# A scan layer, cross-attention and top-1 routed experts with shared expert

A Trainium2 kernel in raw Bass, and a series of changes to it. Each change is traced through the code, then its result is given.

The program runs in stages, each a block with its own instruction queue per engine. `before_attention` runs the input scan, then the output projection, normalisations and the key and value projections through a shared slot schedule. `attention` walks four chunks of queries and four head pairs, `route_and_share` computes the shared expert and scatters tokens by expert, and `experts` runs the routed tiles. Matmul results land in PSUM banks that the scalar and vector engines empty, often as a rounded high part and a low remainder. Semaphores order the queues and the DMAs, and closing waits keep DMAs from outliving the tiles they use.

## The inputs

The reference program's inputs, by name, type and shape:

~~~text
x: float32 [1, 2048, 256]
ctx_1024: float32 [1, 1601, 256]
L0_attn_W_in: float32 [256, 256]
L0_attn_b_in: float32 [256]
L0_attn_log_A: float32 [16, 16]
L0_attn_B_p: float32 [16, 16]
L0_attn_C_p: float32 [16, 16]
L0_attn_W_out: float32 [256, 256]
L0_attn_b_out: float32 [256]
L0_attn_gamma: float32 [256]
L0_attn_beta: float32 [256]
L0_xattn_Wq: float32 [256, 512]
L0_xattn_Wk: float32 [256, 512]
L0_xattn_Wv: float32 [256, 512]
L0_xattn_Wo: float32 [512, 256]
L0_xattn_bo: float32 [256]
L0_ffn_router_w: float32 [16, 256]
L0_ffn_gate_up_proj: float32 [16, 256, 512]
L0_ffn_down_proj: float32 [16, 256, 256]
L0_ffn_shared_gate_w: float32 [1024, 256]
L0_ffn_shared_up_w: float32 [1024, 256]
L0_ffn_shared_down_w: float32 [256, 1024]
~~~

## The kernel

This version passes the check below. Parts that the changes do not touch are left out, as marked.

~~~python
from contextlib import ExitStack
import concourse.bass as bass
from concourse import mybir
F32 = mybir.dt.float32
F32R = mybir.dt.float32r
I32 = mybir.dt.int32
ALU = mybir.AluOpType
ACT = mybir.ActivationFunctionType
AX = mybir.AxisListType
P = 128
S, D = 2048, 256
TILES = S // P
DK = D // P
KEYS = 1601
KEYS_PAD = 1602
KT = (KEYS + P - 1) // P
LAST = KEYS - (KT - 1) * P
HEADS, DH = 8, 64
HID = HEADS * DH
PAIRS = HEADS // 2
QC = 512
CHUNKS = S // QC
QT = QC // P
EPS = 1e-5
TILE_U = 2 * QT
KC = [(0, 402), (402, 400), (802, 400), (1202, 400)]
def before_attention(nc, io, mem):
    K1, K2, V, ident = mem["K1"], mem["K2"], mem["V"], mem["ident"]
    with ExitStack() as ctx:
        def sb(name, shape, dt=F32):
            return ctx.enter_context(nc.sbuf_tensor(name, shape, dt))
        def sem(name):
            return ctx.enter_context(nc.semaphore(name))
# ... lines 34 to 55 left out
        banks = [ctx.enter_context(nc.psum_tensor(f"bank_a{i}", [P, 512], F32)) for i in range(8)]
        d_x = [sem(f"d_xT{c}") for c in range(4)]
        d_win, d_rows = sem("d_win"), sem("d_rows")
        d_ident = sem("d_ident")
        d_ctx, d_wv = sem("d_ctx"), sem("d_wv")
        d_xring = [sem(f"d_xring{i}") for i in range(2)]
        d_dup, d_dup0 = sem("d_dup"), sem("d_dup0")
        d_x1 = sem("d_x1")
        d_x1T = [sem(f"d_x1T{i}") for i in range(2)]
        prep = sem("prep")
        a_exp = sem("a_exp")
        p_in, a_u, v_scan = sem("p_in"), sem("a_u"), sem("v_scan")
        p_out, v_z = sem("p_out"), sem("v_z")
        v_link = sem("v_link")
        v_mv1, v_mv2 = sem("v_mv1"), sem("v_mv2")
# ... lines 71 to 76 left out
        v_shift2, a_x1 = sem("v_shift2"), sem("a_x1")
        p_q0, a_q0, v_q0 = sem("p_q0"), sem("a_q0"), sem("v_q0")
        p_mx0, v_mx0, v_nm0 = sem("p_mx0"), sem("v_mx0"), sem("v_nm0")
        G = TILES // 4
        kunits = [(p, j) for p in range(PAIRS) for j in range(len(KC))]
        kv = ([("k", n) for n in range(4)] + [("v", n) for n in range(8)] + [("k", n) for n in range(4, 8)]
              + [u for n in range(8, KT) for u in (("k", n), ("v", n))] + [("k", n) for n in range(KT, 16)])
        PIECES = TILE_U * len(KC)
        THREE_FROM = 22
        def slots(out=None, key=None, val=None, norm_b=None, shifts=None, norm_c=None, tr=None, query=None, piece=None,
                  low=None):
            def do(f, n, end):
                if f and 0 <= n < end:
                    f(n)
            pieces = iter(range(PIECES))
            for t in range(len(kv) + 4):
                do(out, t, TILES)
                do(norm_b, t - 5, TILES)
                if t % 4 == 1:
                    do(shifts, (t - 9) // 4, G)
                do(norm_c, t - 10, TILES)
                do(tr, t - 12, TILES)
                if t == 16:
                    do(query, 0, 1)
                if t > 16:
                    do(piece, next(pieces, -1), PIECES)
                if t < len(kv):
                    kind, u = kv[t]
                    do(key if kind == "k" else val, u, 16)
                if t > 16:
                    do(piece, next(pieces, -1), PIECES)
                if t < len(kv) and kv[t][0] == "k":
                    do(low, kv[t][1], 16)
                if t >= THREE_FROM:
                    do(piece, next(pieces, -1), PIECES)
        block = ctx.enter_context(nc.Block())
        @block.sync
        def _(sp):
            sp.dma_start(w_in[:], io["w_inT"].rearrange("(k p) n -> p k n", p=P)).then_inc(d_win, 16)
            sp.dma_start(cols[:], io["cols"]).then_inc(d_win, 16)
            for c in range(4):
# ... lines 118 to 129 left out
            load_x(1)
            sp.dma_start(ident[:], io["ident"]).then_inc(d_ident, 16)
            sp.dma_start(wq0[:], io["wq"].rearrange("(k p) n -> p k n", p=P)[:, :, 0:P]).then_inc(d_ident, 16)
            def repeat_keys(p):
                sp.wait_ge(a_khi, 2 * len(KC) * (p + 1))
                for h in (2 * p, 2 * p + 1):
                    sp.dma_start(K1[DH:P, h, :].bitcast(F32), K1[0:DH, h, :].bitcast(F32)
                                 ).then_inc(d_dup if p else d_dup0, 16)
            def store_x1b(g):
                sp.wait_ge(g_x1b, g + 1)
                sp.dma_start(io["x1b"].rearrange("(t p) n -> p t n", p=P)[:, 4 * g:4 * g + 4, :],
                             z[:, 4 * g:4 * g + 4, :]).then_inc(d_x1, 16)
            repeat_keys(0)
            for g in (2, 3):
                sp.wait_ge(v_b, 4 * (g - 1))
                load_x(g)
            store_x1b(0)
            repeat_keys(1)
            for g in range(1, G):
                store_x1b(g)
            repeat_keys(2)
            repeat_keys(3)
            sp.wait_ge(d_x1, 16 * G)
            sp.wait_ge(d_dup, 16 * (HEADS - 2))
        @block.gpsimd
        def _(pool):
            pool.memset(mhalf[:], -0.5).then_inc(g_const, 1)
            pool.wait_ge(g_const, 1)
            pool.memset(K2[DH:DH + 1, :, :].bitcast(F32), 1.0).then_inc(g_const, 1)
            pool.wait_ge(g_const, 2)
# ... lines 160 to 189 left out
        def _(act):
# ... lines 191 to 209 left out
            def transposed(t):
# ... lines 211 to 215 left out
                if t >= QT + 2:
                    act.wait_ge(d_x1T[t % 2], 16 * ((t - QT) // 2))
                act.activation(x1Tb[:, t % 2], banks[t % 2][:, 0:D].rearrange("p (k n) -> p k n", k=DK),
                               ACT.Copy).then_inc(a_t, 1)
                act.wait_ge(a_t, t + 1)
                act.dma_start(io["x1T"].rearrange("(k p) n -> p k n", p=P)[:, :, t * P:(t + 1) * P],
                              x1Tb[:, t % 2]).then_inc(d_x1T[t % 2], 16)
            def norm_c(t):
                if t % 4 == 0:
                    act.wait_ge(v_shift2, t // 4 + 1)
                act.activation(z[:, t], z[:, t], ACT.Identity, bias=shift[:, t:t + 1], scale=rstd[:, 1, t:t + 1]
                               ).then_inc(a_x1, 1)
            def query_high(_):
                act.wait_ge(p_q0, 1)
                for h in range(2):
                    act.activation(Q1[0:DH, h], banks[2][DH * h:DH * h + DH, :], ACT.Copy).then_inc(a_q0, 1)
            slots(key=key_high, val=value, norm_c=norm_c, tr=transposed, query=query_high)
            act.wait_ge(d_x1T[0], 16 * (TILES - QT) // 2)
            act.wait_ge(d_x1T[1], 16 * (TILES - QT) // 2)
        @block.vector
        def _(dve):
            links = [0]
            def link(ins):
                links[0] += 1
                ins.then_inc(v_link, 1)
# ... lines 241 to 243 left out
            dve.tensor_tensor(bB[:], cols[:, 0], cols[:, 2], ALU.mult).then_inc(prep, 1)
            dve.tensor_scalar(decay[:, 1], decay[:, 0], 1.0, None, ALU.add).then_inc(prep, 1)
            dve.wait_ge(prep, 2)
            dve.reciprocal(decay[:, 2], decay[:, 1]).then_inc(prep, 1)
            dve.wait_ge(d_rows, 80)
            for k in range(DK):
                dve.tensor_scalar(w_out[:, k], w_out[:, k], cols[:, 3, k:k + 1], None, ALU.mult).then_inc(prep, 1)
            dve.wait_ge(prep, 3)
            for n in range(8):
# ... lines 253 to 257 left out
                dve.tensor_tensor_scan(u, decay[:, 2, e:e + 1].to_broadcast([P, 512]), u,
                                       state[:, e, c * 512 - 1:c * 512] if c else 0.0,
                                       ALU.mult, ALU.add).then_inc(v_scan, 1)
            def key_low(n):
                p, j = kunits[n]
                k0, kn = KC[j]
                dve.wait_ge(a_khi, 2 * (n + 1))
                for h in range(2):
                    dve.tensor_tensor(K2[0:DH, 2 * p + h, k0:k0 + kn], banks[4 + n % 2][DH * h:DH * h + DH, 0:kn],
                                      K1[0:DH, 2 * p + h, k0:k0 + kn].bitcast(F32), ALU.subtract).then_inc(v_klo, 1)
            def norm_a(t):
                if t == 0:
                    dve.wait_ge(d_rows, 80)
# ... lines 271 to 274 left out
                dve.bn_aggr(mv[:, 0, t], stats[:, t % 4, 0, :]).then_inc(v_mv1, 1)
            def norm_b(t):
                if t % 4 == 0:
                    dve.wait_ge(g_rstd1, t // 4 + 1)
# ... lines 279 to 284 left out
                dve.bn_aggr(mv[:, 1, t], stats[:, t % 4, 1, :]).then_inc(v_mv2, 1)
            def shifts(g):
                dve.wait_ge(g_rstd2, g + 1)
                tiles = slice(4 * g, 4 * g + 4)
                dve.scalar_tensor_tensor(shift[:, tiles], mv[:, 1, tiles, 0], -1.0, rstd[:, 1, tiles], ALU.mult, ALU.mult
                                         ).then_inc(v_shift2, 1)
            def query_low(_):
                for h in range(2):
                    dve.wait_ge(a_q0, h + 1)
                    dve.tensor_tensor(Q1[DH:P, h], banks[2][DH * h:DH * h + DH, :], Q1[0:DH, h].bitcast(F32), ALU.subtract
                                      ).then_inc(v_q0, 1)
            def piece_maximum(n):
                dve.wait_ge(p_mx0, n + 1)
                u, j = n // len(KC), n % len(KC)
                dve.tensor_reduce(mxp[:, 0, u, j:j + 1], banks[2 + (n + 1) % 2][:, 0:KC[j][1]], AX.X, ALU.max
                                  ).then_inc(v_mx0, 1)
            slots(out=norm_a, low=key_low, norm_b=norm_b, shifts=shifts, query=query_low, piece=piece_maximum)
            dve.wait_ge(v_mx0, PIECES)
            dve.tensor_reduce(nm[:, 0], mxp[:, 0], AX.X, ALU.max, negate=True).then_inc(v_nm0, 1)
            dve.wait_ge(v_nm0, 1)
        @block.tensor
        def _(pe):
            for n in range(8):
# ... lines 308 to 319 left out
            def out_proj(t):
# ... lines 321 to 326 left out
                mm.then_inc(p_out, 1)
            def key(n):
                p, j = kunits[n]
                k0, kn = KC[j]
# ... lines 331 to 337 left out
                mm.then_inc(p_k, 1)
            def val(n):
                rows_n = P if n < KT - 1 else LAST
                if n == 0:
# ... lines 342 to 348 left out
            def transpose(t):
                if t == 0:
                    pe.wait_ge(d_ident, 32)
                pe.wait_ge(a_x1, t + 1)
                if t >= 2:
                    pe.wait_ge(a_t, t - 1)
                for k in range(DK):
                    mm = pe.transpose(banks[t % 2][:, k * P:(k + 1) * P], z[:, t, k * P:(k + 1) * P], ident[:])
                mm.then_inc(p_t, 1)
            def query(_):
                pe.wait_ge(a_t, QT)
                pe.wait_ge(v_z, TILES)
                for k in range(DK):
                    mm = pe.matmul(banks[2][:], wq0[:, k, :], x1T[:, k, :], start=(k == 0), stop=(k == DK - 1))
                mm.then_inc(p_q0, 1)
            def piece(n):
                u, j = n // len(KC), n % len(KC)
                h, i = u // QT, u % QT
# ... lines 367 to 375 left out
STEP_MX = 1 + 2 * QT * len(KC)
CHUNK_MISC = 2 * PAIRS + 2
G_ADDS = KT - 1
DIVS = 8
LAST_V = (3, 5, 7, 9, 11, 12)
SEED = 1
DIVIDE_AFTER = (2, 4, 6, 9, 12, 15, 18, 21)
OUTPUT_AT = (9, 11)
RESIDUAL_AFTER = [3 * (t - 1) for t in OUTPUT_AT]
RING = 4
def attention(nc, io, mem):
    K1, K2, V, ident = mem["K1"], mem["K2"], mem["V"], mem["ident"]
    x1T, mxp, nm = mem["x1T"], mem["mxp"], mem["nm"]
    with ExitStack() as ctx:
        def sb(name, shape, dt=F32):
            return ctx.enter_context(nc.sbuf_tensor(name, shape, dt))
        def sem(name):
            return ctx.enter_context(nc.semaphore(name))
# ... lines 394 to 412 left out
        st = [ctx.enter_context(nc.psum_tensor(f"st{i}", [P, 2 * QC], F32)) for i in range(2)]
        av = ctx.enter_context(nc.psum_tensor("av", [P, QC], F32))
        misc = ctx.enter_context(nc.psum_tensor("misc", [P, QC], F32))
        mx = [ctx.enter_context(nc.psum_tensor(f"mx{i}", [P, QC], F32)) for i in range(2)]
# ... lines 417 to 432 left out
        def rows_of(t):
            return P if t < KT - 1 else LAST
        def max_use(c, p):
            return c * CHUNK_MISC + (2 * p + 2 if p else 0)
# ... lines 437 to 440 left out
        LAST_SUM_USE = CHUNKS * CHUNK_MISC
# ... lines 442 to 445 left out
        def _(sp):
            def queries(F, par, n):
                sp.wait_ge(a_hi, (F + 1) * 2)
                sp.sem_inc(s_free, 1)
                if n:
                    sp.wait_ge(p_qk, SEED + (F - 1) * KT)
                sp.sem_inc(s_free, 1)
                sp.dma_start(Q2[0:DH, par].bitcast(F32), Q1[par][0:DH].bitcast(F32)).then_inc(d_q2[par], 16)
# ... lines 454 to 459 left out
            def store(c):
                sp.wait_ge(v_x2, (c + 1) * QT)
                sp.sem_inc(s_free, 1)
                sp.dma_start(io["x2"].rearrange("(t p) n -> p t n", p=P)[:, bass.ds(c * QT, QT), :], x1[:]).then_inc(d_x2, 16)
                sp.sem_inc(s_free, 1)
            def chunk(c, first, last):
                for p in range(PAIRS):
                    F = c * PAIRS + (p + 1)
                    maxima(c * PAIRS + p, p % 2)
                    if not (last and p == PAIRS - 1):
                        queries(F, parity(p), True)
                    if p == PAIRS - 2 and not last:
                        sp.wait_ge(p_q, (c + 1) * PAIRS)
                        sp.sem_inc(s_free, 1)
                        sp.sem_inc(s_free, 1)
                        sp.dma_start(x1T[:], io["x1T"].rearrange("(k p) n -> p k n", p=P)[:, :, bass.ds((c + 1) * QC, QC)]
                                     ).then_inc(d_x1Tc, 16)
                    if p == 1 and not first:
                        store(c - 1)
                        sp.wait_ge(d_x2, c * 16)
                        sp.sem_inc(s_free, 1)
                        sp.dma_start(x1[:], io["x1b"].rearrange("(t p) n -> p t n", p=P)[:, bass.ds(c * QT, QT), :]
                                     ).then_inc(d_x1c, 16)
            queries(0, 0, False)
            sp.dma_start(wq[:], io["wq"].rearrange("(k p) n -> p k n", p=P)).then_inc(d_wq, 16)
            sp.dma_start(wo[:], io["wo"].rearrange("(k p) n -> p k n", p=P)).then_inc(d_wo, 16)
            sp.dma_start(x1[:], io["x1b"].rearrange("(t p) n -> p t n", p=P)[:, 0:QT, :]).then_inc(d_x1c, 16)
            chunk(0, True, False)
            with sp.Fori(1, CHUNKS - 1) as c:
                chunk(c, False, False)
            chunk(CHUNKS - 1, False, True)
            sp.wait_ge(p_qk, SEED + (CHUNKS * PAIRS - 1) * KT)
            for c in range(CHUNKS - 1):
                sp.dma_start(mem["x2"][:, c * QT:(c + 1) * QT], io["x2"].rearrange("(t p) n -> p t n", p=P)[:, c * QT:(c + 1) * QT, :]
# ... lines 494 to 497 left out
        def _(pool):
            pool.sem_inc(g_add, G_ADDS)
            pool.memset(ones[:], 1.0).then_inc(g_ones, 1)
            pool.wait_ge(g_ones, 1)
            pool.memset(mhalf3[:], -0.5).then_inc(g_ones, 1)
            pool.wait_ge(g_ones, 2)
            pool.memset(eps3[:], EPS).then_inc(g_ones, 1)
            pool.wait_ge(g_ones, 3)
            def inverse(c):
                pool.wait_ge(v_mv3, (c + 1) * QT)
                pool.tensor_tensor(ve3[:], mv3[:, :, 1], eps3[:], ALU.add).then_inc(g_link3, 1)
                pool.wait_ge(g_link3, c + 1)
                pool.tensor_tensor(rstd3[:], ve3[:], mhalf3[:], ALU.pow).then_inc(g_rs3, 1)
                pool.wait_ge(g_rs3, c + 1)
            def chunk(c, first, last):
                for p in range(PAIRS):
                    shared = LAST_V if last and p == PAIRS - 1 else ()
                    for n, t in enumerate(t for t in range(1, KT) if t not in shared):
                        if p == 0 and t == KT - 1 and not first:
                            inverse(c - 1)
                        r = rows_of(t)
                        pool.wait_ge(a_probs, (c * PAIRS + p) * KT + (2 + t + 1))
                        if n == 0:
                            pool.wait_ge(p_sum, SEED + c * PAIRS + p)
                            so_far = probs[:, (p * KT) % RING]
                        else:
                            so_far = accG
                            pool.wait_ge(g_add, (c * PAIRS + p) * G_ADDS + (G_ADDS + n))
                        pool.tensor_tensor(accG[0:r], so_far[0:r], probs[0:r, (p * KT + t) % RING], ALU.add).then_inc(g_add, 1)
            chunk(0, True, False)
            with pool.Fori(1, CHUNKS - 1) as c:
                chunk(c, False, False)
            chunk(CHUNKS - 1, False, True)
        @block.scalar
        def _(act):
# ... lines 533 to 560 left out
            def chunk(c, first, last):
                for p in range(PAIRS):
                    ahead = not (last and p == PAIRS - 1)
                    F = c * PAIRS + (p + 1)
                    if ahead:
                        q_high(F, parity(p), 0, True)
                        q_high(F, parity(p), 1, True)
                    if p > 0:
                        copy_av(c, p - 1)
                    elif not first:
                        copy_av(c - 1, PAIRS - 1)
                    for t in range(KT):
                        exp(c, p, t)
# ... lines 574 to 580 left out
        def _(dve):
# ... lines 582 to 638 left out
            def chunk(c, first, last):
                for p in range(PAIRS):
                    ahead = not (last and p == PAIRS - 1)
                    F = c * PAIRS + (p + 1)
# ... lines 643 to 684 left out
        def _(pe):
# ... lines 686 to 690 left out
            def q_proj(pair, par):
                for k in range(DK):
                    mm = pe.matmul(mx[par][:], wq[:, k, pair * P:(pair + 1) * P], x1T[:, k, :],
                                   start=(k == 0), stop=(k == DK - 1))
                mm.then_inc(p_q, 1)
# ... lines 696 to 733 left out
            def sums(c, p, use, shared=False):
                S0 = c * PAIRS + p
                parts = [accG]
                if shared:
                    parts.append(accL)
                    pe.wait_ge(v_add, len(LAST_V))
                    pe.wait_ge(g_add, CHUNKS * PAIRS * G_ADDS + G_ADDS - len(LAST_V))
                else:
                    pe.wait_ge(g_add, (S0 + 2) * G_ADDS)
# ... lines 743 to 770 left out
            def chunk(c, first, last):
                for p in range(PAIRS):
# ... lines 773 to 782 left out
                    max_transpose(c, p)
                    scores_1(c, p, 1)
                    if ahead:
                        pe.wait_ge(v_mx, use - 1)
                        if first and p == 0:
                            pe.wait_ge(d_wq, 16)
                        if pair == 0:
                            pe.wait_ge(d_x1Tc, (c + 1) * 16)
                        q_proj(pair, par)
                    if before:
                        values(*before, KT - 1)
                    scores_2(c, p, 0)
                    scores_2(c, p, 1)
# ... lines 796 to 816 left out
EXPERTS, FE = 16, 256
SF = 1024
FK = SF // P
ETILES = TILES + EXPERTS - 1
GRID_REV, GRID_THR, GRID_J, GRID_ID = 0, EXPERTS, EXPERTS + TILES, EXPERTS + TILES + ETILES
GRID = GRID_ID + TILES
ROW = D + 1
ZT = 4
def route_and_share(nc, io, mem):
    x2, pos, te, ident = mem["x2"], mem["pos"], mem["te"], mem["ident"]
    w_gate_up, w_down = mem["w_gate_up"], mem["w_down"]
    with ExitStack() as ctx:
        def sb(name, shape, dt=F32):
            return ctx.enter_context(nc.sbuf_tensor(name, shape, dt))
        def sem(name):
            return ctx.enter_context(nc.semaphore(name))
# ... lines 833 to 862 left out
        bt = [ctx.enter_context(nc.psum_tensor(f"bt{i}", [P, 512], F32)) for i in range(2)]
        bg = [ctx.enter_context(nc.psum_tensor(f"bg{i}", [P, 512], F32)) for i in range(2)]
        bu = [ctx.enter_context(nc.psum_tensor(f"bu{i}", [P, 512], F32)) for i in range(2)]
        br = ctx.enter_context(nc.psum_tensor("br", [P, 512], F32))
        bp = ctx.enter_context(nc.psum_tensor("bp", [P, 512], F32))
# ... lines 868 to 875 left out
        a_sc, v_oh, p_px, v_pos, v_score, g_x2s = (sem("a_sc"), sem("v_oh"), sem("p_px"), sem("v_pos"),
                                                   sem("v_score"), sem("g_x2s"))
        a_whi, v_wlo, v_xlo = sem("a_whi"), sem("v_wlo"), sem("v_xlo")
        p_gu, a_silu, v_h, p_dn, v_base = sem("p_gu"), sem("a_silu"), sem("v_h"), sem("p_dn"), sem("v_base")
        LOGITS_AT = {0: 0, 2: 1, 4: 2, 6: 3}
        lgT = work[0:EXPERTS, :, :, :].rearrange("p a t n -> p (a t n)")
        def bank_of(t):
            return (bt[0], bt[1], br, bp)[t] if t < QT else bt[t % 2]
        def tiles_at(f):
            return [t for t in (QT + 2 * f, QT + 2 * f + 1) if t < TILES]
        block = ctx.enter_context(nc.Block())
        @block.sync
        def _(sp):
            sp.dma_start(wr[:], io["routerT"].rearrange("(k p) n -> p k n", p=P)).then_inc(d_r, 16)
            sp.dma_start(grid[:], io["grid"]).then_inc(d_r, 16)
            sp.dma_start(upper[:], io["upper"]).then_inc(d_r, 16)
            sp.dma_start(wd[:], io["s_downT"].rearrange("(k p) n -> p k n", p=P)).then_inc(d_wd, 16)
            sp.wait_ge(g_zero, 1)
            for t in range(0, ETILES, ZT):
                n = min(ZT, ETILES - t)
                sp.dma_start(io["sorted_x"].rearrange("(t p) n -> p t n", p=P)[:, t:t + n, :],
                             zero[:].unsqueeze(1).to_broadcast([P, n, ROW])
                             ).then_inc(d_zero, 16)
            def load_gate_up(e):
                sp.dma_start(w_gate_up[:, e * DK:(e + 4) * DK, :],
                             io["gate_up"].rearrange("e (k p) n -> p (e k) n", p=P)[:, e * DK:(e + 4) * DK, :]
                             ).then_inc(mem["d_experts"], 16)
            for e in range(4, EXPERTS, 4):
                load_gate_up(e)
            down_rows = io["down"].rearrange("e (k p) n -> p (e k) n", p=P)
            sp.dma_start(w_down[:, 0:EXPERTS, :], down_rows[:, 0:EXPERTS, :]).then_inc(mem["d_experts"], 16)
            sp.wait_ge(v_wlo, 2 * FK)
            load_gate_up(0)
            sp.wait_ge(d_zero, 16 * ((ETILES + ZT - 1) // ZT))
            sp.wait_ge(d_scatter, 16 * TILES)
            sp.wait_ge(p_gu, CHUNKS * FK)
            for r in range(UNROLL):
                sp.dma_start(mem["xs"][:, r], io["sorted_x"].rearrange("(t p) n -> p t n", p=P)[:, r, :]
                             ).then_inc(mem["d_xs"][r], 16)
            sp.dma_start(w_down[:, EXPERTS:2 * EXPERTS, :], down_rows[:, EXPERTS:2 * EXPERTS, :]
                         ).then_inc(mem["d_experts"], 16)
        @block.gpsimd
        def _(pool):
# ... lines 919 to 925 left out
            pool.tensor_tensor(rsl[:, 1], rsl[:, 0], constl[:, 1], ALU.pow).then_inc(g_rsl, 1)
            pool.memset(zero[:], 0.0).then_inc(g_zero, 1)
            pool.wait_ge(g_zero, 1)
            pool.memset(allone[:], 1.0).then_inc(g_zero, 1)
            pool.wait_ge(g_zero, 2)
            pool.memset(onesr[:], 1.0).then_inc(g_zero, 1)
            pool.wait_ge(g_zero, 3)
            pool.memset(carry[:, 0, :], 0.0).then_inc(g_zero, 1)
            pool.wait_ge(g_zero, 4)
            pool.wait_ge(v_score, 2)
            pool.wait_ge(v_last, QT)
            for half in range(2):
# ... lines 938 to 942 left out
                for n, t in enumerate(tiles):
                    pool.tensor_scalar(x2s[:, n, 0:D], x2[:, t], esc[:, 2, t:t + 1], 0.0, ALU.mult, ALU.add
                                       ).then_inc(g_x2s, 1)
                pool.tensor_copy(x2s[:, :, D], grid[:, GRID_ID + tiles[0]:GRID_ID + tiles[-1] + 1]).then_inc(g_zero, 1)
                if not half:
                    pool.wait_ge(v_pos, 1)
                    pool.wait_ge(d_zero, 16 * ((ETILES + ZT - 1) // ZT))
                pool.wait_ge(g_zero, 4 + half + 1)
                for n, t in enumerate(tiles):
                    pool.wait_ge(g_x2s, t + 1)
                    pool.indirect_dma_start(io["sorted_x"][:, :], bass.IndirectOffsetOnAxis(pos[:, t:t + 1], 0),
                                            x2s[:, n, :], None).then_inc(d_scatter, 16)
        @block.scalar
        def _(act):
            def cut_high(f):
                act.wait_ge(d_gu, 32)
                for n in range(2):
                    act.activation(wgu[n][0][:, :, f * P:(f + 1) * P], uncut[n][:, :, f * P:(f + 1) * P], ACT.Copy
                                   ).then_inc(a_whi, 1)
            def copy_transposed(tiles):
                for t in tiles:
                    act.wait_ge(p_tr, t + 1)
                    act.activation(x2T[0][:, :, t * P:(t + 1) * P], bank_of(t)[:, 0:D].rearrange("p (k n) -> p k n", k=DK),
                                   ACT.Copy).then_inc(a_tr, 1)
            def gates(c):
                for f in range(FK):
                    if isinstance(c, int):
                        copy_transposed(tiles_at(f)[:1])
                    act.wait_ge(p_gu, c * FK + (f + 1))
                    act.activation(hT[:, f], bg[f % 2][:], ACT.Silu).then_inc(a_silu, 1)
                    if isinstance(c, int) and f + 2 < FK:
                        cut_high(f + 2)
                    if isinstance(c, int):
                        copy_transposed(tiles_at(f)[1:])
                    if isinstance(c, int) and f in LOGITS_AT:
                        act.wait_ge(p_lgT, 2 * LOGITS_AT[f] + 1)
                        act.activation(lgT, br[0:EXPERTS, :], ACT.Copy).then_inc(a_lgT, 1)
            cut_high(0)
            copy_transposed(range(QT))
            cut_high(1)
            act.wait_ge(d_r, 48)
            act.activation(wr_parts[0][:], wr[:], ACT.Copy).then_inc(a_wr, 1)
            gates(0)
            act.wait_ge(v_route, 2)
            act.activation(esc[:, 0], top[:], ACT.Exp, scale=-1.0).then_inc(a_sc, 1)
            with act.Fori(1, CHUNKS) as c:
                gates(c)
        @block.vector
        def _(dve):
# ... lines 992 to 1000 left out
            def choose():
# ... lines 1002 to 1010 left out
                dve.wait_ge(a_sc, 1)
                dve.tensor_scalar(esc[:, 1], esc[:, 0], 1.0, None, ALU.add).then_inc(v_score, 1)
                dve.wait_ge(v_score, 1)
                dve.reciprocal(esc[:, 2], esc[:, 1]).then_inc(v_score, 1)
            def count():
                dve.wait_ge(p_px, 1)
                dve.wait_ge(g_zero, 4)
                for t in range(TILES):
                    step(dve.tensor_tensor(carry[:, t + 1], bp[:, 256 + t * EXPERTS:256 + (t + 1) * EXPERTS], carry[:, t],
# ... lines 1020 to 1043 left out
            def residual(c, tiles=range(QT)):
                dve.wait_ge(g_x2s, TILES // 2 if isinstance(c, int) else TILES)
                for i in tiles:
                    dve.wait_ge(p_dn, c * QT + (i + 1))
                    t = c * QT + i
                    xx = x2[:, t] if isinstance(t, int) else x2[:, bass.ds(t, 1), :].squeeze(1)
                    dve.tensor_tensor(xx, bt[i % 2][:, 0:D], xx, ALU.add).then_inc(v_base, 1)
            def x_low(tiles):
                for t in tiles:
                    dve.wait_ge(a_tr, t + 1)
                    tile = slice(t * P, (t + 1) * P)
                    dve.tensor_tensor(x2T[1][:, :, tile], bank_of(t)[:, 0:D].rearrange("p (k n) -> p k n", k=DK),
                                      x2T[0][:, :, tile].bitcast(F32), ALU.subtract).then_inc(v_xlo, 1)
            def w_low(f):
                for n in range(2):
                    cols = slice(f * P, (f + 1) * P)
                    dve.wait_ge(a_whi, 2 * f + n + 1)
                    dve.tensor_tensor(wgu[n][1][:, :, cols], uncut[n][:, :, cols], wgu[n][0][:, :, cols].bitcast(F32),
                                      ALU.subtract).then_inc(v_wlo, 1)
            w_low(0)
            x_low(range(QT))
            w_low(1)
            for i in range(QT):
                dve.bn_stats(stl[:, i], mem["x1"][:, i]).then_inc(v_mvl, 1)
            for i in range(QT):
                dve.wait_ge(v_mvl, i + 1)
                dve.bn_aggr(mvl[:, i], stl[:, i]).then_inc(v_mvl, 1)
            dve.wait_ge(g_rsl, 1)
            for i in range(QT):
                dve.tensor_scalar(x2[:, TILES - QT + i], mem["x1"][:, i], mvl[:, i, 0:1], rsl[:, 1, i:i + 1],
                                  ALU.subtract, ALU.mult).then_inc(v_last, 1)
            dve.wait_ge(a_wr, 1)
            dve.tensor_tensor(wr_parts[1][:], wr[:], wr_parts[0][:].bitcast(F32), ALU.subtract).then_inc(v_wr, 1)
            for f in range(FK):
# ... lines 1078 to 1093 left out
        def _(pe):
# ... lines 1095 to 1110 left out
            def transposes(tiles):
                for t in tiles:
                    if t >= TILES - QT:
                        pe.wait_ge(v_last, t - (TILES - QT) + 1)
                    elif t % QT == 0:
                        pe.wait_ge(d_x2i[t // QT], 16)
                    if t >= QT:
                        pe.wait_ge(v_xlo, t - 1)
                    for k in range(DK):
                        mm = pe.transpose(bank_of(t)[:, k * P:(k + 1) * P], x2[:, t, k * P:(k + 1) * P], ident[:])
                    mm.then_inc(p_tr, 1)
            def gate_up(c, f):
                cols = slice(c * 512, (c + 1) * 512) if isinstance(c, int) else bass.ds(c * 512, 512)
                if f >= 2 or not isinstance(c, int):
                    pe.wait_ge(v_h, c * FK + max(f - 1, 0))
                if isinstance(c, int):
                    pe.wait_ge(v_wlo, 2 * (f + 1))
                for w, bank in zip(wgu, (bg, bu)):
                    products = [(w[0], x2T[0]), (w[1], x2T[0]), (w[0], x2T[1])]
                    for k in range(DK):
                        for n, (wp, xp) in enumerate(products):
                            mm = pe.matmul(bank[f % 2][:], wp[:, k, f * P:(f + 1) * P], xp[:, k, cols],
                                           start=(k == n == 0), stop=(k == DK - 1 and n == len(products) - 1))
                    if bank is bg and isinstance(c, int):
                        transposes(tiles_at(f)[:1])
                mm.then_inc(p_gu, 1)
# ... lines 1137 to 1144 left out
                            pe.wait_ge(v_h, c * FK + FK)
                        mm = pe.matmul(bt[i % 2][:, 0:D], hT[:, f, i * P:(i + 1) * P], wd[:, f, :],
                                       start=(f == 0), stop=(f == FK - 1))
                    mm.then_inc(p_dn, 1)
            transposes(range(QT))
            pe.wait_ge(v_xlo, QT)
            for f in range(FK):
                gate_up(0, f)
                transposes(tiles_at(f)[1:])
                if f == 0:
                    pe.wait_ge(d_r, 48)
                    pe.wait_ge(v_wr, 1)
                if f in LOGITS_AT:
                    logits(LOGITS_AT[f])
                if f - 1 in LOGITS_AT:
                    logits_by_token(LOGITS_AT[f - 1])
            pe.wait_ge(d_wd, 16)
            down(0, (0, 1))
            pe.wait_ge(v_oh, 1)
            pe.wait_ge(g_zero, 2)
            pe.matmul(bp[:, 0:256], upper[:], oneh[:].rearrange("p t n -> p (t n)"), start=True, stop=True)
            pe.matmul(bp[:, 256:512], allone[:], oneh[:].rearrange("p t n -> p (t n)"), start=True, stop=True
                      ).then_inc(p_px, 1)
            down(0, (2, 3))
            with pe.Fori(1, CHUNKS) as c:
                for f in range(FK):
                    gate_up(c, f)
                down(c)
UNROLL = 6
TURNS = (ETILES - 1) // UNROLL
def experts(nc, io, mem):
    base, pos, te, ident = mem["x2"], mem["pos"], mem["te"], mem["ident"]
    w_gate_up, w_down = mem["w_gate_up"], mem["w_down"]
    with ExitStack() as ctx:
        def sb(name, shape, dt=F32):
            return ctx.enter_context(nc.sbuf_tensor(name, shape, dt))
        def sem(name):
            return ctx.enter_context(nc.semaphore(name))
# ... lines 1183 to 1198 left out
        bx = [ctx.enter_context(nc.psum_tensor(f"bx{i}", [P, 512], F32)) for i in range(2)]
        bgu = [ctx.enter_context(nc.psum_tensor(f"bgu{i}", [P, 512], F32)) for i in range(2)]
        bh = [ctx.enter_context(nc.psum_tensor(f"bh{i}", [P, 512], F32)) for i in range(2)]
        by = [ctx.enter_context(nc.psum_tensor(f"by{i}", [P, 512], F32)) for i in range(2)]
# ... lines 1203 to 1214 left out
        def _(sp):
            xs_rows = io["sorted_x"].rearrange("(t p) n -> p t n", p=P)
            def load(j, r):
                sp.dma_start(xs[:, r], xs_rows[:, bass.ds(j, 1), :].squeeze(1)).then_inc(d_xs[r], 16)
            with sp.Fori(0, TURNS - 1) as i:
                for r in range(UNROLL):
                    sp.wait_ge(p_x, i * UNROLL + (r + 1))
                    sp.wait_ge(v_row, i * UNROLL + (r + 1))
                    sp.sem_inc(s_turn, 1)
                    load(i * UNROLL + (r + UNROLL), r)
            for j in range(TURNS * UNROLL, ETILES):
                sp.wait_ge(p_x, j - UNROLL + 1)
                sp.wait_ge(v_row, j - UNROLL + 1)
                load(j, j % UNROLL)
            for r in range(UNROLL):
                sp.wait_ge(d_y[r], 16 * ((ETILES - 1 - r) // UNROLL + 1))
            for g in range(TILES // 4):
                sp.dma_start(yg[:, 4 * g:4 * g + 4, :],
                             io["routed"][1:S + 1, :].rearrange("(t p) n -> p t n", p=P)[:, 4 * g:4 * g + 4, :]
                             ).then_inc(d_yg[g], 16)
            out_rows = io["out"].rearrange("(t p) n -> p t n", p=P)
            for t in range(0, TILES, 2):
                sp.wait_ge(a_out, t + 2)
                sp.dma_start(out_rows[:, t:t + 2, :], base[:, t:t + 2, :]).then_inc(d_out, 16)
            sp.wait_ge(d_out, 16 * TILES // 2)
        @block.gpsimd
        def _(pool):
            pool.memset(mhalf4[:], -0.5).then_inc(g_c4, 1)
            pool.wait_ge(g_c4, 1)
            pool.memset(eps4[:], EPS).then_inc(g_c4, 1)
            pool.wait_ge(g_c4, 2)
            def store(j, r, turn):
                pool.wait_ge(v_y, j + 1)
                pool.sem_inc(g_c4, 1)
                if r or turn is not None:
                    before = (r - 1) % UNROLL
                    pool.wait_ge(d_y[before], 16 * ((0 if turn is None else turn) + (1 if r else 0)))
                    pool.sem_inc(g_c4, 1)
                pool.indirect_dma_start(io["routed"][:, :], bass.IndirectOffsetOnAxis(row[:, r:r + 1], 0),
                                        ysb[:, r, :], None).then_inc(d_y[r], 16)
            for r in range(UNROLL):
                store(r, r, None)
            with pool.Fori(1, TURNS) as i:
                for r in range(UNROLL):
                    store(i * UNROLL + r, r, i)
            for j in range(TURNS * UNROLL, ETILES):
                store(j, j % UNROLL, j // UNROLL)
            def inverse(g):
                pool.wait_ge(v_mv4, 4 * (g + 1))
                pool.tensor_tensor(ve4[:, 4 * g:4 * g + 4], mv4[:, 4 * g:4 * g + 4, 1], eps4[:], ALU.add).then_inc(g_l4, 1)
                pool.wait_ge(g_l4, g + 1)
                pool.tensor_tensor(rstd4[:, 4 * g:4 * g + 4], ve4[:, 4 * g:4 * g + 4], mhalf4[:], ALU.pow).then_inc(g_r4, 1)
            for g in range(4):
                inverse(g)
        @block.scalar
        def _(act):
            def copy_x(j, r):
                act.wait_ge(p_x, j + 1)
                act.activation(xsT[:, r], bx[r % 2][:, 0:D], ACT.Copy).then_inc(a_x, 1)
            def gate(j, r):
                act.wait_ge(p_e, j + 1)
                act.activation(sil[:, r], bgu[r % 2][:, 0:FE], ACT.Silu).then_inc(a_s, 1)
            copy_x(0, 0)
            copy_x(1, 1)
            gate(0, 0)
            with act.Fori(0, TURNS - 1) as i:
                for n in range(UNROLL):
                    copy_x(i * UNROLL + (n + 2), (2 + n) % UNROLL)
                    gate(i * UNROLL + (n + 1), (1 + n) % UNROLL)
            for j in range((TURNS - 1) * UNROLL + 1, ETILES):
                if j + 1 < ETILES:
                    copy_x(j + 1, (j + 1) % UNROLL)
                gate(j, j % UNROLL)
            for t in range(TILES):
                if t % 4 == 0:
                    act.wait_ge(v_shift, t // 4 + 1)
                act.activation(base[:, t], base[:, t], ACT.Identity, bias=shift4[:, t:t + 1], scale=rstd4[:, t:t + 1]
                               ).then_inc(a_out, 1)
        @block.vector
        def _(dve):
# ... lines 1295 to 1349 left out
            def gate_up(j, r, e):
                pe.wait_ge(a_x, j + 1)
                for k in range(DK):
                    mm = pe.matmul(bgu[r % 2][:], xsT[:, r, k * P:(k + 1) * P],
                                   w_gate_up[:, bass.ds(e * DK + k, 1), :].squeeze(1), start=(k == 0), stop=(k == DK - 1))
                mm.then_inc(p_e, 1)
# ... lines 1356 to 1392 left out
def program(nc, io, stages=3):
    with ExitStack() as outer:
        def sb(name, shape, dt=F32):
            return outer.enter_context(nc.sbuf_tensor(name, shape, dt))
        def next_address():
            return (nc.sbuf_base + 31) // 32 * 32
        mem = {"ident": sb("ident", [P, P]),
               "x1": sb("x1", [P, QT, D])}
        start = next_address()
        mem["x2"] = nc.alloc_sbuf_tensor_at("x2", [P, TILES, D], F32, offset=start)
        mem["uncut"] = nc.alloc_sbuf_tensor_at("uncut", [P, 2, DK, SF], F32, offset=start + 4 * TILES * D)
        mem["d_x2i"] = [outer.enter_context(nc.semaphore(f"d_x2i{c}")) for c in range(CHUNKS - 1)]
        mem["d_gu"] = outer.enter_context(nc.semaphore("d_gu"))
        mem["d_xs"] = [outer.enter_context(nc.semaphore(f"d_xs{i}")) for i in range(UNROLL)]
        mem["d_experts"] = outer.enter_context(nc.semaphore("d_experts"))
        with ExitStack() as ctx:
            for name, shape, dt in (("K1", [P, HEADS, KEYS_PAD], F32R), ("K2", [P, HEADS, KEYS_PAD], F32R),
                                    ("V", [P, KT, HID], F32),
# ... lines 1411 to 1413 left out
                mem[name] = ctx.enter_context(nc.sbuf_tensor(name, shape, dt))
            mem["Q1"] = [ctx.enter_context(nc.sbuf_tensor("Q1a", [P, 2, QC], F32R))]
# ... lines 1416 to 1429 left out
_SCRATCH = {"x1b": (S, D), "x1T": (D, S), "x2": (S, D), "sorted_x": (ETILES * P, ROW), "routed": (S + 1, D)}
def kernel(x, ctx_1024, L0_attn_W_in, L0_attn_b_in, L0_attn_log_A, L0_attn_B_p, L0_attn_C_p, L0_attn_W_out,
# ... lines 1432 to 1438 left out
    host = {
# ... lines 1440 to 1448 left out
        "grid": np.concatenate([np.tile(np.concatenate([EXPERTS - np.arange(EXPERTS), P * np.arange(TILES), np.arange(ETILES)]
# ... lines 1450 to 1454 left out
    for name, a in host.items():
        a = np.ascontiguousarray(a)
        arrays["in_" + name] = a
        io[name] = nc.dram_tensor("in_" + name, a.shape, mybir.dt.from_np(a.dtype), kind="ExternalInput").ap()
    for name, shape in _SCRATCH.items():
        io[name] = nc.dram_tensor("scratch_" + name, shape, F32, kind="Internal").ap()
    io["out"] = nc.dram_tensor("out_0", (S, D), F32, kind="ExternalOutput").ap()
# ... lines 1462 to 1465 left out
~~~

## The check

Each version is built for the chip and then run in the instruction-level simulator with its race detector on. The run must end, and the outputs must be finite and agree with the reference within bounds. A version can fail by a data race (a PSUM bank conflict among them), a semaphore race, a deadlock, NaN or inf, wrong values, a read of memory that it has not written, or a refusal by the build. The simulator fills memory that was never written with NaN and refuses most reads of bytes that still belong to an earlier tile.

## Change 1, to the kernel above

~~~diff
--- before.py
+++ after.py
@@ -59,7 +59,8 @@
         d_ident = sem("d_ident")
         d_ctx, d_wv = sem("d_ctx"), sem("d_wv")
         d_xring = [sem(f"d_xring{i}") for i in range(2)]
-        d_dup, d_dup0 = sem("d_dup"), sem("d_dup0")
+        d_dup0 = sem("d_dup0")
+        d_dup = mem["d_dup"]
         d_x1 = sem("d_x1")
         d_x1T = [sem(f"d_x1T{i}") for i in range(2)]
         prep = sem("prep")
@@ -145,12 +146,12 @@
                 load_x(g)
             store_x1b(0)
             repeat_keys(1)
-            for g in range(1, G):
-                store_x1b(g)
+            store_x1b(1)
             repeat_keys(2)
+            store_x1b(2)
+            store_x1b(3)
             repeat_keys(3)
             sp.wait_ge(d_x1, 16 * G)
-            sp.wait_ge(d_dup, 16 * (HEADS - 2))
         @block.gpsimd
         def _(pool):
             pool.memset(mhalf[:], -0.5).then_inc(g_const, 1)
@@ -480,8 +481,8 @@
                         sp.sem_inc(s_free, 1)
                         sp.dma_start(x1[:], io["x1b"].rearrange("(t p) n -> p t n", p=P)[:, bass.ds(c * QT, QT), :]
                                      ).then_inc(d_x1c, 16)
+            sp.dma_start(wq[:], io["wq"].rearrange("(k p) n -> p k n", p=P)).then_inc(d_wq, 16)
             queries(0, 0, False)
-            sp.dma_start(wq[:], io["wq"].rearrange("(k p) n -> p k n", p=P)).then_inc(d_wq, 16)
             sp.dma_start(wo[:], io["wo"].rearrange("(k p) n -> p k n", p=P)).then_inc(d_wo, 16)
             sp.dma_start(x1[:], io["x1b"].rearrange("(t p) n -> p t n", p=P)[:, 0:QT, :]).then_inc(d_x1c, 16)
             chunk(0, True, False)
@@ -786,6 +787,7 @@
                         pe.wait_ge(v_mx, use - 1)
                         if first and p == 0:
                             pe.wait_ge(d_wq, 16)
+                            pe.wait_ge(mem["d_dup"], (HEADS - 2) * 16)
                         if pair == 0:
                             pe.wait_ge(d_x1Tc, (c + 1) * 16)
                         q_proj(pair, par)
@@ -1401,6 +1403,7 @@
         start = next_address()
         mem["x2"] = nc.alloc_sbuf_tensor_at("x2", [P, TILES, D], F32, offset=start)
         mem["uncut"] = nc.alloc_sbuf_tensor_at("uncut", [P, 2, DK, SF], F32, offset=start + 4 * TILES * D)
+        mem["d_dup"] = outer.enter_context(nc.semaphore("d_dup"))
         mem["d_x2i"] = [outer.enter_context(nc.semaphore(f"d_x2i{c}")) for c in range(CHUNKS - 1)]
         mem["d_gu"] = outer.enter_context(nc.semaphore("d_gu"))
         mem["d_xs"] = [outer.enter_context(nc.semaphore(f"d_xs{i}")) for i in range(UNROLL)]
~~~

The change moves `d_dup` to program scope, reorders the `x1b` stores and key copies, issues the `wq` load before `queries(0, 0, False)`, and replaces the closing `d_dup` wait with one on the tensor queue in `attention`. Two things are to be checked: whether every read of `K1[DH:P]` for heads 2 to 7 follows the new `d_dup` wait, and whether the `wq` load finds its bytes free.

`repeat_keys(p)` issues two copies per pair. Pairs 1 to 3 add 3 × 2 × 16 = 96 to `d_dup`, and `pe.wait_ge(mem["d_dup"], (HEADS - 2) * 16)` asks for 6 × 16 = 96, so all six copies must have landed. In `before_attention`, `h, i = u // QT, u % QT` with u below 8 gives heads 0 and 1 only, and `wq0` holds columns 0:P, the queries of those two heads. Queries for heads 2 to 7 first come from `q_proj`, and the wait stands before the first `q_proj` on the tensor queue. Every such read follows it.

At the end of `before_attention`, `sp.wait_ge(d_x1, 16 * G)` has joined the four stores out of `z`, and the scalar queue has joined the `x1Tb` stores at 96 per semaphore. Only key copies can still run. They touch `K1`, which `mem` keeps, and count on a program-scope semaphore, so `wq`, a separate tile, is clear of them. The load's former `a_hi` wait guarded query halves, and its reader still waits for `d_wq`.

Verdict: it passes the check.

Result: the version passed the check.

## Change 2, to the kernel above

~~~diff
--- before.py
+++ after.py
@@ -82,13 +82,10 @@
         kv = ([("k", n) for n in range(4)] + [("v", n) for n in range(8)] + [("k", n) for n in range(4, 8)]
               + [u for n in range(8, KT) for u in (("k", n), ("v", n))] + [("k", n) for n in range(KT, 16)])
         PIECES = TILE_U * len(KC)
-        THREE_FROM = 22
-        def slots(out=None, key=None, val=None, norm_b=None, shifts=None, norm_c=None, tr=None, query=None, piece=None,
-                  low=None):
+        def slots(out=None, key=None, val=None, norm_b=None, shifts=None, norm_c=None, tr=None, query=None, piece=None):
             def do(f, n, end):
                 if f and 0 <= n < end:
                     f(n)
-            pieces = iter(range(PIECES))
             for t in range(len(kv) + 4):
                 do(out, t, TILES)
                 do(norm_b, t - 5, TILES)
@@ -99,16 +96,12 @@
                 if t == 16:
                     do(query, 0, 1)
                 if t > 16:
-                    do(piece, next(pieces, -1), PIECES)
+                    do(piece, 2 * (t - 17), PIECES)
                 if t < len(kv):
                     kind, u = kv[t]
                     do(key if kind == "k" else val, u, 16)
                 if t > 16:
-                    do(piece, next(pieces, -1), PIECES)
-                if t < len(kv) and kv[t][0] == "k":
-                    do(low, kv[t][1], 16)
-                if t >= THREE_FROM:
-                    do(piece, next(pieces, -1), PIECES)
+                    do(piece, 2 * (t - 17) + 1, PIECES)
         block = ctx.enter_context(nc.Block())
         @block.sync
         def _(sp):
@@ -298,7 +291,7 @@
                 u, j = n // len(KC), n % len(KC)
                 dve.tensor_reduce(mxp[:, 0, u, j:j + 1], banks[2 + (n + 1) % 2][:, 0:KC[j][1]], AX.X, ALU.max
                                   ).then_inc(v_mx0, 1)
-            slots(out=norm_a, low=key_low, norm_b=norm_b, shifts=shifts, query=query_low, piece=piece_maximum)
+            slots(out=norm_a, key=key_low, norm_b=norm_b, shifts=shifts, query=query_low, piece=piece_maximum)
             dve.wait_ge(v_mx0, PIECES)
             dve.tensor_reduce(nm[:, 0], mxp[:, 0], AX.X, ALU.max, negate=True).then_inc(v_nm0, 1)
             dve.wait_ge(v_nm0, 1)
@@ -879,8 +872,6 @@
         p_gu, a_silu, v_h, p_dn, v_base = sem("p_gu"), sem("a_silu"), sem("v_h"), sem("p_dn"), sem("v_base")
         LOGITS_AT = {0: 0, 2: 1, 4: 2, 6: 3}
         lgT = work[0:EXPERTS, :, :, :].rearrange("p a t n -> p (a t n)")
-        def bank_of(t):
-            return (bt[0], bt[1], br, bp)[t] if t < QT else bt[t % 2]
         def tiles_at(f):
             return [t for t in (QT + 2 * f, QT + 2 * f + 1) if t < TILES]
         block = ctx.enter_context(nc.Block())
@@ -962,7 +953,7 @@
             def copy_transposed(tiles):
                 for t in tiles:
                     act.wait_ge(p_tr, t + 1)
-                    act.activation(x2T[0][:, :, t * P:(t + 1) * P], bank_of(t)[:, 0:D].rearrange("p (k n) -> p k n", k=DK),
+                    act.activation(x2T[0][:, :, t * P:(t + 1) * P], bt[t % 2][:, 0:D].rearrange("p (k n) -> p k n", k=DK),
                                    ACT.Copy).then_inc(a_tr, 1)
             def gates(c):
                 for f in range(FK):
@@ -977,8 +968,8 @@
                     if isinstance(c, int) and f in LOGITS_AT:
                         act.wait_ge(p_lgT, 2 * LOGITS_AT[f] + 1)
                         act.activation(lgT, br[0:EXPERTS, :], ACT.Copy).then_inc(a_lgT, 1)
+            copy_transposed(range(QT))
             cut_high(0)
-            copy_transposed(range(QT))
             cut_high(1)
             act.wait_ge(d_r, 48)
             act.activation(wr_parts[0][:], wr[:], ACT.Copy).then_inc(a_wr, 1)
@@ -1052,7 +1043,7 @@
                 for t in tiles:
                     dve.wait_ge(a_tr, t + 1)
                     tile = slice(t * P, (t + 1) * P)
-                    dve.tensor_tensor(x2T[1][:, :, tile], bank_of(t)[:, 0:D].rearrange("p (k n) -> p k n", k=DK),
+                    dve.tensor_tensor(x2T[1][:, :, tile], bt[t % 2][:, 0:D].rearrange("p (k n) -> p k n", k=DK),
                                       x2T[0][:, :, tile].bitcast(F32), ALU.subtract).then_inc(v_xlo, 1)
             def w_low(f):
                 for n in range(2):
@@ -1060,14 +1051,14 @@
                     dve.wait_ge(a_whi, 2 * f + n + 1)
                     dve.tensor_tensor(wgu[n][1][:, :, cols], uncut[n][:, :, cols], wgu[n][0][:, :, cols].bitcast(F32),
                                       ALU.subtract).then_inc(v_wlo, 1)
-            w_low(0)
-            x_low(range(QT))
-            w_low(1)
             for i in range(QT):
                 dve.bn_stats(stl[:, i], mem["x1"][:, i]).then_inc(v_mvl, 1)
             for i in range(QT):
                 dve.wait_ge(v_mvl, i + 1)
                 dve.bn_aggr(mvl[:, i], stl[:, i]).then_inc(v_mvl, 1)
+            x_low(range(QT))
+            w_low(0)
+            w_low(1)
             dve.wait_ge(g_rsl, 1)
             for i in range(QT):
                 dve.tensor_scalar(x2[:, TILES - QT + i], mem["x1"][:, i], mvl[:, i, 0:1], rsl[:, 1, i:i + 1],
@@ -1114,10 +1105,10 @@
                         pe.wait_ge(v_last, t - (TILES - QT) + 1)
                     elif t % QT == 0:
                         pe.wait_ge(d_x2i[t // QT], 16)
-                    if t >= QT:
+                    if t >= 2:
                         pe.wait_ge(v_xlo, t - 1)
                     for k in range(DK):
-                        mm = pe.transpose(bank_of(t)[:, k * P:(k + 1) * P], x2[:, t, k * P:(k + 1) * P], ident[:])
+                        mm = pe.transpose(bt[t % 2][:, k * P:(k + 1) * P], x2[:, t, k * P:(k + 1) * P], ident[:])
                     mm.then_inc(p_tr, 1)
             def gate_up(c, f):
                 cols = slice(c * 512, (c + 1) * 512) if isinstance(c, int) else bass.ds(c * 512, 512)
@@ -1148,6 +1139,7 @@
                     mm.then_inc(p_dn, 1)
             transposes(range(QT))
             pe.wait_ge(v_xlo, QT)
+            pe.wait_ge(g_zero, 2)
             for f in range(FK):
                 gate_up(0, f)
                 transposes(tiles_at(f)[1:])
~~~

The change gives each slot two pieces with `key_low` between them, transposes every tile through `bt[t % 2]`, reorders the early routing work, and adds a `g_zero` wait before the gate loop. Two things are to be checked: whether `slots` issues all `PIECES` in an order free of circular waits, and whether each `bt` bank is read by `copy_transposed` and `x_low` before its next transpose.

`kv` has 29 units, so there are 33 slots. Slots 17 to 32 call pieces 2(t − 17) and 2(t − 17) + 1, which is 0 to 31 once each, equal to `PIECES` = 8 × 4. The tensor, scalar and vector queues walk the same slots. On the vector queue a slot runs piece, `key_low`, piece, and `key_low(n)` waits for `a_khi` at 2(n + 1), fed by the key unit at that same position. Pieces alternate between two banks, so a piece overwrites one emptied in the slot before. Key units alternate between banks 4 and 5. Each dependence points backwards, and no circle arises.

`transposes`, `copy_transposed` and `x_low` all name `bt[t % 2]`. From t = 2 the tensor queue waits for `v_xlo` at t − 1, the `x_low` of tile t − 2, which itself waited for `a_tr` at t − 1. Both readers are done before the bank is rewritten. The four early copies precede `cut_high(0)`, and `x_low(range(QT))` precedes `w_low(0)`, so neither waits for weights. `g_zero` reaches 2 with two memsets placed ahead of `pool.wait_ge(v_score, 2)`.

Verdict: it passes the check.

Result: the version passed the check.

## Change 3, on top of change 2

~~~diff
--- before.py
+++ after.py
@@ -1153,7 +1153,6 @@
             pe.wait_ge(d_wd, 16)
             down(0, (0, 1))
             pe.wait_ge(v_oh, 1)
-            pe.wait_ge(g_zero, 2)
             pe.matmul(bp[:, 0:256], upper[:], oneh[:].rearrange("p t n -> p (t n)"), start=True, stop=True)
             pe.matmul(bp[:, 256:512], allone[:], oneh[:].rearrange("p t n -> p (t n)"), start=True, stop=True
                       ).then_inc(p_px, 1)
@@ -1225,10 +1224,10 @@
                              io["routed"][1:S + 1, :].rearrange("(t p) n -> p t n", p=P)[:, 4 * g:4 * g + 4, :]
                              ).then_inc(d_yg[g], 16)
             out_rows = io["out"].rearrange("(t p) n -> p t n", p=P)
-            for t in range(0, TILES, 2):
-                sp.wait_ge(a_out, t + 2)
-                sp.dma_start(out_rows[:, t:t + 2, :], base[:, t:t + 2, :]).then_inc(d_out, 16)
-            sp.wait_ge(d_out, 16 * TILES // 2)
+            for g in range(TILES // 4):
+                sp.wait_ge(a_out, 4 * (g + 1))
+                sp.dma_start(out_rows[:, 4 * g:4 * g + 4, :], base[:, 4 * g:4 * g + 4, :]).then_inc(d_out, 16)
+            sp.wait_ge(d_out, 16 * TILES // 4)
         @block.gpsimd
         def _(pool):
             pool.memset(mhalf4[:], -0.5).then_inc(g_c4, 1)
~~~

The change drops the tensor queue's `g_zero` wait before the two `bp` matmuls and stores the output in groups of four tiles instead of two. Two things are to be checked: whether an earlier wait on the same queue already orders the `allone` memset before its matmul, and whether the `a_out` and `d_out` thresholds cover every tile stored and every store issued.

The pool queue memsets `zero`, waits for `g_zero` at 1, then memsets `allone`, whose completion makes the count 2. In the version it starts from, the tensor queue already has `pe.wait_ge(g_zero, 2)` between `pe.wait_ge(v_xlo, QT)` and its loop over `f`. Both `bp` matmuls stand after that loop and after `down(0, (0, 1))` on the same queue. The dropped wait asked for the same count, so `allone` is written before its matmul. `oneh` keeps `pe.wait_ge(v_oh, 1)`, and `upper` is covered by `pe.wait_ge(d_r, 48)` at f = 0.

The scalar queue adds 1 to `a_out` for each tile from 0 to 15, and the Trainium skill (PSUM — Partial Sum Buffer) states that ScalarE's queue is strict FIFO. Group g stores tiles 4g to 4g + 3 after `a_out` reaches 4(g + 1): 4, 8, 12, 16. The slices cover all 16 tiles. Four stores add 4 × 16 = 64, and `16 * TILES // 4` is 64, so the sync queue ends only when every store has landed.

Verdict: it passes the check.

Result: the version passed the check.

## Change 4, on top of change 1

~~~diff
--- before.py
+++ after.py
@@ -1116,10 +1116,10 @@
                         pe.wait_ge(v_last, t - (TILES - QT) + 1)
                     elif t % QT == 0:
                         pe.wait_ge(d_x2i[t // QT], 16)
-                    if t >= QT:
+                    if t >= 2:
                         pe.wait_ge(v_xlo, t - 1)
                     for k in range(DK):
-                        mm = pe.transpose(bank_of(t)[:, k * P:(k + 1) * P], x2[:, t, k * P:(k + 1) * P], ident[:])
+                        mm = pe.transpose(bt[t % 2][:, k * P:(k + 1) * P], x2[:, t, k * P:(k + 1) * P], ident[:])
                     mm.then_inc(p_tr, 1)
             def gate_up(c, f):
                 cols = slice(c * 512, (c + 1) * 512) if isinstance(c, int) else bass.ds(c * 512, 512)
@@ -1150,6 +1150,7 @@
                     mm.then_inc(p_dn, 1)
             transposes(range(QT))
             pe.wait_ge(v_xlo, QT)
+            pe.wait_ge(g_zero, 2)
             for f in range(FK):
                 gate_up(0, f)
                 transposes(tiles_at(f)[1:])
~~~

The change makes `transposes` write `bt[t % 2]` for every tile, waits on `v_xlo` from the third tile on, and adds a `g_zero` wait before the gate loop. Two things are to be checked: whether the `v_xlo` and `g_zero` waits can be met without a circular wait, and whether `copy_transposed` and `x_low` read each tile from the bank that `transposes` wrote.

Tile 2 waits for `v_xlo` at 1 and tile 3 for 2. Tiles 0 and 1 need no such wait: the scalar queue copies them after `cut_high(0)`, which waits only for `d_gu`, and the vector queue runs their `x_low` after `w_low(0)`. `g_zero` reaches 2 with the memsets of `zero` and `allone`, ahead of `pool.wait_ge(v_score, 2)`. These waits form no circle.

`copy_transposed` and `x_low` still read `bank_of(t)`, which for t < QT is `(bt[0], bt[1], br, bp)[t]`. `transposes` now puts tile 2 in `bt[0]` and tile 3 in `bt[1]`. When `p_tr` reaches 3, the scalar queue reads `br[:, 0:D]` for tile 2. The logits that use `br` come inside the gate loop, behind `pe.wait_ge(v_xlo, QT)`, so this stage has not yet written `br`.

`br` is the seventh bank, after two each of `bt`, `bg` and `bu`. In `attention` the two `st` tensors take four banks, `av` and `misc` one each, and `mx[0]` is the seventh. The read meets bytes still owned by `mx[0]`; on a chip it would copy stale attention data into `x2T`.

Verdict: it reads memory that it has not written, or goes out of bounds.

Result: the version read memory that it had not written, or went out of bounds.

~~~text
RuntimeError: Attempt to read data for psum tensor br (id: 21) accessed memory that's potentially conflicting with
  - mx0 (line 417, 
~~~

## Change 5, on top of change 1

~~~diff
--- before.py
+++ after.py
@@ -81,7 +81,8 @@
         G = TILES // 4
         kunits = [(p, j) for p in range(PAIRS) for j in range(len(KC))]
         kv = ([("k", n) for n in range(4)] + [("v", n) for n in range(8)] + [("k", n) for n in range(4, 8)]
-              + [u for n in range(8, KT) for u in (("k", n), ("v", n))] + [("k", n) for n in range(KT, 16)])
+              + [u for n in range(4) for u in (("k", 8 + 2 * n), ("k", 9 + 2 * n), ("v", 8 + n))]
+              + [("v", n) for n in range(12, KT)])
         PIECES = TILE_U * len(KC)
         THREE_FROM = 22
         def slots(out=None, key=None, val=None, norm_b=None, shifts=None, norm_c=None, tr=None, query=None, piece=None,
@@ -481,8 +482,8 @@
                         sp.sem_inc(s_free, 1)
                         sp.dma_start(x1[:], io["x1b"].rearrange("(t p) n -> p t n", p=P)[:, bass.ds(c * QT, QT), :]
                                      ).then_inc(d_x1c, 16)
+            queries(0, 0, False)
             sp.dma_start(wq[:], io["wq"].rearrange("(k p) n -> p k n", p=P)).then_inc(d_wq, 16)
-            queries(0, 0, False)
             sp.dma_start(wo[:], io["wo"].rearrange("(k p) n -> p k n", p=P)).then_inc(d_wo, 16)
             sp.dma_start(x1[:], io["x1b"].rearrange("(t p) n -> p t n", p=P)[:, 0:QT, :]).then_inc(d_x1c, 16)
             chunk(0, True, False)
@@ -979,8 +980,8 @@
                     if isinstance(c, int) and f in LOGITS_AT:
                         act.wait_ge(p_lgT, 2 * LOGITS_AT[f] + 1)
                         act.activation(lgT, br[0:EXPERTS, :], ACT.Copy).then_inc(a_lgT, 1)
+            copy_transposed(range(QT))
             cut_high(0)
-            copy_transposed(range(QT))
             cut_high(1)
             act.wait_ge(d_r, 48)
             act.activation(wr_parts[0][:], wr[:], ACT.Copy).then_inc(a_wr, 1)
@@ -1054,7 +1055,7 @@
                 for t in tiles:
                     dve.wait_ge(a_tr, t + 1)
                     tile = slice(t * P, (t + 1) * P)
-                    dve.tensor_tensor(x2T[1][:, :, tile], bank_of(t)[:, 0:D].rearrange("p (k n) -> p k n", k=DK),
+                    dve.tensor_tensor(x2T[1][:, :, tile], bt[t % 2][:, 0:D].rearrange("p (k n) -> p k n", k=DK),
                                       x2T[0][:, :, tile].bitcast(F32), ALU.subtract).then_inc(v_xlo, 1)
             def w_low(f):
                 for n in range(2):
~~~

The change reorders the later units in `kv`, puts `queries(0, 0, False)` before the `wq` load, runs `copy_transposed` before `cut_high(0)`, and makes `x_low` read `bt[t % 2]`. Two things are to be checked: whether the new `kv` lists every key and value unit once and in rising order, and whether `x_low` reads each tile from the bank that `transposes` filled.

After the first 16 units the new tail gives two keys and a value four times, then value 12: 12 + 1 = 13, so 29 units in all. Keys 0 to 15 and values 0 to 12 each appear once and in rising order, so counts such as `a_khi` at 2(n + 1) keep their meaning. The four early copies now precede `cut_high(0)`. They need `p_tr` at 1 to 4, which the tensor queue gives without waiting for `x_low`, because its `v_xlo` wait starts at t = QT.

`transposes` and `copy_transposed` use `bank_of(t)`: tile 2 goes through `br`, tile 3 through `bp`. `x_low` reads `bt[0]` for tile 2 and `bt[1]` for tile 3. `bt[0]` still holds tile 0, because tile 4's transpose waits for `v_xlo` at 3. The read is ordered and of written bytes, but of another tile.

So `x2T[1]` for tile 2 becomes tile 0 minus tile 2's high part. In `gate_up`, the products of `w[0]` with `x2T[0]` and `x2T[1]` add up, tile 2's high part cancels, and tile 0's projection remains. Tile 3 likewise receives tile 1's. Tokens 256 to 511 come out wrong.

Verdict: it gives wrong values.

Result: the version gave wrong values.

~~~text
output 0 (1, 2048, 256): relative error 3.805e-01 (under 2e-2 is asked for); farthest at (0, 460, 247): 1.8675026893615723 for -3.3775153160095215
~~~

## Change 6, to the kernel above

~~~diff
--- before.py
+++ after.py
@@ -1052,7 +1052,7 @@
                 for t in tiles:
                     dve.wait_ge(a_tr, t + 1)
                     tile = slice(t * P, (t + 1) * P)
-                    dve.tensor_tensor(x2T[1][:, :, tile], bank_of(t)[:, 0:D].rearrange("p (k n) -> p k n", k=DK),
+                    dve.tensor_tensor(x2T[1][:, :, tile], bt[t % 2][:, 0:D].rearrange("p (k n) -> p k n", k=DK),
                                       x2T[0][:, :, tile].bitcast(F32), ALU.subtract).then_inc(v_xlo, 1)
             def w_low(f):
                 for n in range(2):
@@ -1060,9 +1060,6 @@
                     dve.wait_ge(a_whi, 2 * f + n + 1)
                     dve.tensor_tensor(wgu[n][1][:, :, cols], uncut[n][:, :, cols], wgu[n][0][:, :, cols].bitcast(F32),
                                       ALU.subtract).then_inc(v_wlo, 1)
-            w_low(0)
-            x_low(range(QT))
-            w_low(1)
             for i in range(QT):
                 dve.bn_stats(stl[:, i], mem["x1"][:, i]).then_inc(v_mvl, 1)
             for i in range(QT):
~~~

The change makes `x_low` read `bt[t % 2]` and removes the calls `w_low(0)`, `x_low(range(QT))` and `w_low(1)` ahead of the `bn_stats` loop. Two things are to be checked: whether `v_xlo` and `v_wlo` still reach the counts that the tensor queue awaits before `gate_up(0, 0)`'s matmuls, and whether `x_low` reads each tile from the bank that `transposes` filled.

`transposes(range(QT))` has no `v_xlo` wait below t = QT, so `p_tr` reaches 4. The tensor queue then meets `pe.wait_ge(v_xlo, QT)`, four increments. `x_low` adds one per tile, and the removed `x_low(range(QT))` was the call for tiles 0 to 3. Any `x_low` from tile 4 on first waits for `a_tr` at 5 or more. The scalar queue reaches `a_tr` = 4 with `copy_transposed(range(QT))`; the fifth lies in `gates(0)`, where tile 4 waits for `p_tr` at 5. That transpose sits inside `gate_up(0, 0)`, behind the `v_xlo` wait.

The circle is closed: tensor holds at `v_xlo` 0 of 4, vector at `a_tr` 4 of 5, scalar at `p_tr` 4 of 5. `v_wlo` falls short too: without f = 0 and 1 it can reach 12, below the sync queue's `2 * FK` = 16. On the tensor queue the `v_wlo` wait stands behind the `v_xlo` one.

`bt[t % 2]` equals `bank_of(t)` from tile 4 on. It differs only for tiles 2 and 3, whose `x_low` no longer runs, so every queue stays parked before that matters.

Verdict: it deadlocks.

Result: the version deadlocked.

~~~text
DeadlockException: Deadlock detected!
simulate(): machine quiescent with 29 timeline(s) still parked — deadlock:
  core 0 I-10390: parked on DeviceAcquire { device: Engine { engine: Activation, component: WAIT_STAGE }, role: OTHER, parts: DeviceParts { mask: 65535, mode: 0 } }
  core 0 I-7338: parked on SemWait { wait: SyncWait { sync_type: semaphore, id: 219, ant_name: Some("v_wlo"), wait_mode: sem_ge_imm, wait_value: Some(16), wait_reg: None }, receive_overhead_ns: 0 }
  core 0 I-7369: parked on SemWait { wait: SyncWait { sync_type: semaphore, id: 216, ant_name: Some("v_score"), wait_mode: sem_ge_imm, wait_value: Some(2), wait_reg: None }, receive_overhead_ns: 8 }
[cut]
~~~

## Change 7, on top of change 1

~~~diff
--- before.py
+++ after.py
@@ -81,7 +81,8 @@
         G = TILES // 4
         kunits = [(p, j) for p in range(PAIRS) for j in range(len(KC))]
         kv = ([("k", n) for n in range(4)] + [("v", n) for n in range(8)] + [("k", n) for n in range(4, 8)]
-              + [u for n in range(8, KT) for u in (("k", n), ("v", n))] + [("k", n) for n in range(KT, 16)])
+              + [u for n in range(4) for u in (("k", 8 + 2 * n), ("k", 9 + 2 * n), ("v", 8 + n))]
+              + [("v", n) for n in range(12, KT)])
         PIECES = TILE_U * len(KC)
         THREE_FROM = 22
         def slots(out=None, key=None, val=None, norm_b=None, shifts=None, norm_c=None, tr=None, query=None, piece=None,
@@ -299,7 +300,7 @@
                 u, j = n // len(KC), n % len(KC)
                 dve.tensor_reduce(mxp[:, 0, u, j:j + 1], banks[2 + (n + 1) % 2][:, 0:KC[j][1]], AX.X, ALU.max
                                   ).then_inc(v_mx0, 1)
-            slots(out=norm_a, low=key_low, norm_b=norm_b, shifts=shifts, query=query_low, piece=piece_maximum)
+            slots(out=norm_a, key=key_low, norm_b=norm_b, shifts=shifts, query=query_low, piece=piece_maximum)
             dve.wait_ge(v_mx0, PIECES)
             dve.tensor_reduce(nm[:, 0], mxp[:, 0], AX.X, ALU.max, negate=True).then_inc(v_nm0, 1)
             dve.wait_ge(v_nm0, 1)
@@ -481,8 +482,8 @@
                         sp.sem_inc(s_free, 1)
                         sp.dma_start(x1[:], io["x1b"].rearrange("(t p) n -> p t n", p=P)[:, bass.ds(c * QT, QT), :]
                                      ).then_inc(d_x1c, 16)
+            queries(0, 0, False)
             sp.dma_start(wq[:], io["wq"].rearrange("(k p) n -> p k n", p=P)).then_inc(d_wq, 16)
-            queries(0, 0, False)
             sp.dma_start(wo[:], io["wo"].rearrange("(k p) n -> p k n", p=P)).then_inc(d_wo, 16)
             sp.dma_start(x1[:], io["x1b"].rearrange("(t p) n -> p t n", p=P)[:, 0:QT, :]).then_inc(d_x1c, 16)
             chunk(0, True, False)
@@ -787,7 +788,6 @@
                         pe.wait_ge(v_mx, use - 1)
                         if first and p == 0:
                             pe.wait_ge(d_wq, 16)
-                            pe.wait_ge(mem["d_dup"], (HEADS - 2) * 16)
                         if pair == 0:
                             pe.wait_ge(d_x1Tc, (c + 1) * 16)
                         q_proj(pair, par)
~~~

The change reorders the later units in `kv`, moves `key_low` to the key position of each slot, issues `queries(0, 0, False)` before the `wq` load, and removes the tensor queue's `d_dup` wait. Two things are to be checked: whether the vector and tensor queues' new orders are free of circular waits, and whether reads of `K1[DH:P]` for heads 2 to 7 follow the DMAs that write it.

`next(pieces, -1)` runs alike on every queue that walks the slots: slots 17 to 21 draw two, later slots three, and piece 31 comes in slot 29. The tail of `kv` lists keys 8 to 15 and values 8 to 12 once, rising. From slot 22 the tensor queue runs piece, key, piece, piece, and the vector queue piece, `key_low`, piece, piece. A slot's third piece reuses the bank of its first, whose maximum precedes `key_low`. `key_low(n)` needs `a_khi` at 2(n + 1), fed by `key(n)`, which stands before the second piece. Each dependence looks back.

The six key copies stand on the sync queue ahead of the `wq` load. That load spans 128 partitions, hence all 16 engines, and the Trainium skill (DMA: Bandwidth & Descriptors) states that an engine's semaphore increment lands only after every earlier write from that engine. `d_wq` at 16 therefore implies the copies have landed. `pe.wait_ge(d_wq, 16)` precedes the first `q_proj`, and `wq0` gave queries for heads 0 and 1 only, so scores for heads 2 to 7 follow it.

Verdict: it passes the check.

Result: the version passed the check.
